# Staging the latent-attention projections in SBUF and running the projection pipeline a group further ahead

A Trainium2 kernel in raw Bass, reviewed for correctness before it was run.

## The reference

~~~python
import numpy as np
import jax
import jax.numpy as jnp
def _softmax(x, axis=-1):
    return jax.nn.softmax(x, axis=axis)
def _gelu(x):
    return jax.nn.gelu(x, approximate=True)
def _silu(x):
    return jax.nn.silu(x)
def _sigmoid(x):
    return jax.nn.sigmoid(x)
def _layernorm(x, axis=-1, eps=1e-05):
    m = jnp.mean(x, axis=axis, keepdims=True)
    v = jnp.var(x, axis=axis, keepdims=True)
    return (x - m) / jnp.sqrt(v + eps)
def _scatter_add(tgt, idx, src, axis=0):
    return tgt.at[idx].add(src)
def _segment_sum(src, seg, n):
    return jax.ops.segment_sum(src, seg, n)
kernel_name = 'mk_macaron_d1_jaxref_r8_ae5a44'
def setup_inputs(seed: int=0):
    np.random.seed(seed)
    _w = jnp.asarray
    def _L0_attn_setup():
        import jax, jax.numpy as jnp
        import numpy as np
        B, T, D = (2, 256, 128)
        H = 16
        HD = D // H
        DL = 64
        NR = 64
        EPS = 1.1920929e-07
        def _rms_norm(x, w):
            ms = jnp.mean(jnp.square(x), axis=-1, keepdims=True)
            return x * jax.lax.rsqrt(ms + EPS) * w
        key = jax.random.key(seed)
        ks = jax.random.split(key, 10)
        s = 0.02
        return {'x': jax.random.normal(ks[0], (B, T, D), dtype=jnp.float32), 'W_DQ': jax.random.normal(ks[1], (DL, HD), dtype=jnp.float32) * s, 'W_UQ': jax.random.normal(ks[2], (HD, DL), dtype=jnp.float32) * s, 'W_DKV': jax.random.normal(ks[3], (2 * DL, HD), dtype=jnp.float32) * s, 'W_UKV': jax.random.normal(ks[4], (2 * HD, 2 * DL), dtype=jnp.float32) * s, 'W_QR': jax.random.normal(ks[5], (NR, HD), dtype=jnp.float32) * s, 'W_KR': jax.random.normal(ks[6], (NR, HD), dtype=jnp.float32) * s, 'W_O': jax.random.normal(ks[7], (HD, HD), dtype=jnp.float32) * s, 'q_norm_w': jnp.ones((HD,), dtype=jnp.float32), 'k_norm_w': jnp.ones((HD,), dtype=jnp.float32)}
    _L0_attn_in = _L0_attn_setup()
    def _L0_ffn_setup():
        import jax, jax.numpy as jnp
        import numpy as np
        DIM = 128
        DEPTH = 2
        HEADS = 8
        DIM_HEAD = 64
        WINDOW = 64
        INNER = HEADS * DIM_HEAD
        HID = int(DIM * 4 * 2 / 3)
        B, N = (2, 1024)
        QK_SCALE = 8.0
        def shift_token(t):
            t1, t2 = jnp.split(t, 2, axis=-1)
            t2 = jnp.pad(t2, ((0, 0), (1, 0), (0, 0)))[:, :-1]
            return jnp.concatenate([t1, t2], axis=-1)
        def l2norm(t):
            return t / jnp.clip(jnp.linalg.norm(t, axis=-1, keepdims=True), 1e-12)
        def rotate_half(x):
            x1, x2 = jnp.split(x, 2, axis=-1)
            return jnp.concatenate([-x2, x1], axis=-1)
        def rotary_xpos(q, k):
            n = q.shape[-2]
            half_idx = jnp.arange(0, DIM_HEAD, 2, dtype=jnp.float32)
            inv_freq = 1.0 / 10000.0 ** (half_idx / DIM_HEAD)
            t = jnp.arange(n, dtype=jnp.float32)
            freqs = t[:, None] * inv_freq[None, :]
            freqs = jnp.concatenate([freqs, freqs], axis=-1)
            base = (half_idx + 0.4 * DIM_HEAD) / (1.4 * DIM_HEAD)
            power = (t - n // 2) / float(WINDOW // 2)
            scale = base[None, :] ** power[:, None]
            scale = jnp.concatenate([scale, scale], axis=-1)
            cos, sin = (jnp.cos(freqs), jnp.sin(freqs))
            q = q * cos * scale + rotate_half(q) * sin * scale
            k = k * cos / scale + rotate_half(k) * sin / scale
            return (q, k)
        def local_attention(q, k, v):
            b, h, n, d = q.shape
            w = n // WINDOW
            bq = q.reshape(b, h, w, WINDOW, d) * QK_SCALE
            bk = k.reshape(b, h, w, WINDOW, d)
            bv = v.reshape(b, h, w, WINDOW, d)
            def look_around(t):
                p = jnp.pad(t, ((0, 0), (0, 0), (1, 0), (0, 0), (0, 0)))
                return jnp.concatenate([p[:, :, :w], p[:, :, 1:]], axis=3)
            bk, bv = (look_around(bk), look_around(bv))
            bt = jnp.arange(n).reshape(w, WINDOW)
            btp = jnp.pad(bt, ((1, 0), (0, 0)), constant_values=-1)
            btk = jnp.concatenate([btp[:w], btp[1:]], axis=1)
            sim = jnp.einsum('bhwid,bhwjd->bhwij', bq, bk)
            i = bt[:, :, None]
            j = btk[:, None, :]
            mask = (i < j) | (i > j + WINDOW) | (j == -1)
            sim = jnp.where(mask, -jnp.finfo(sim.dtype).max, sim)
            attn = jax.nn.softmax(sim, axis=-1)
            out = jnp.einsum('bhwij,bhwjd->bhwid', attn, bv)
            return out.reshape(b, h, n, d)
        def _layer(x, wqkv, qs, ksc, wo, lg, lb, w1, b1, w2, b2):
            b, n, _ = x.shape
            h = shift_token(x)
            qkv = h @ wqkv
            q, k, v = jnp.split(qkv, 3, axis=-1)
            to_heads = lambda t: t.reshape(b, n, HEADS, DIM_HEAD).transpose(0, 2, 1, 3)
            q, k, v = (to_heads(q), to_heads(k), to_heads(v))
            q = l2norm(q) * qs
            k = l2norm(k) * ksc
            q, k = rotary_xpos(q, k)
            o = local_attention(q, k, v)
            o = o.transpose(0, 2, 1, 3).reshape(b, n, INNER)
            x = x + o @ wo
            h = shift_token(x)
            mu = h.mean(-1, keepdims=True)
            var = h.var(-1, keepdims=True)
            h = (h - mu) / jnp.sqrt(var + 1e-05) * lg + lb
            h = h @ w1 + b1
            a, g = jnp.split(h, 2, axis=-1)
            h = a * jax.nn.gelu(g, approximate=False)
            x = x + h @ w2 + b2
            return x
        key = jax.random.key(seed)
        ks = jax.random.split(key, 6)
        return {'x': jax.random.normal(ks[0], (B, N, DIM), jnp.float32), 'wqkv': jax.random.normal(ks[1], (DEPTH, DIM, 3 * INNER), jnp.float32) * 0.02, 'q_scale': jnp.ones((DEPTH, DIM_HEAD), jnp.float32), 'k_scale': jnp.ones((DEPTH, DIM_HEAD), jnp.float32), 'wo': jax.random.normal(ks[2], (DEPTH, INNER, DIM), jnp.float32) * 0.02, 'ln_g': jnp.ones((DEPTH, DIM), jnp.float32), 'ln_b': jnp.zeros((DEPTH, DIM), jnp.float32), 'w1': jax.random.normal(ks[3], (DEPTH, DIM, 2 * HID), jnp.float32) * 0.02, 'b1': jnp.zeros((DEPTH, 2 * HID), jnp.float32), 'w2': jax.random.normal(ks[4], (DEPTH, HID, DIM), jnp.float32) * 0.02, 'b2': jnp.zeros((DEPTH, DIM), jnp.float32)}
    _L0_ffn_in = _L0_ffn_setup()
    _d = {'L0_attn_x': _L0_attn_in['x'], 'L0_attn_W_DQ': _L0_attn_in['W_DQ'], 'L0_attn_W_UQ': _L0_attn_in['W_UQ'], 'L0_attn_W_DKV': _L0_attn_in['W_DKV'], 'L0_attn_W_UKV': _L0_attn_in['W_UKV'], 'L0_attn_W_QR': _L0_attn_in['W_QR'], 'L0_attn_W_KR': _L0_attn_in['W_KR'], 'L0_attn_W_O': _L0_attn_in['W_O'], 'L0_attn_q_norm_w': _L0_attn_in['q_norm_w'], 'L0_attn_k_norm_w': _L0_attn_in['k_norm_w'], 'L0_ffn_wqkv': _L0_ffn_in['wqkv'], 'L0_ffn_q_scale': _L0_ffn_in['q_scale'], 'L0_ffn_k_scale': _L0_ffn_in['k_scale'], 'L0_ffn_wo': _L0_ffn_in['wo'], 'L0_ffn_ln_g': _L0_ffn_in['ln_g'], 'L0_ffn_ln_b': _L0_ffn_in['ln_b'], 'L0_ffn_w1': _L0_ffn_in['w1'], 'L0_ffn_b1': _L0_ffn_in['b1'], 'L0_ffn_w2': _L0_ffn_in['w2'], 'L0_ffn_b2': _L0_ffn_in['b2']}
    _x0 = _d['L0_attn_x']
    _d['L0_attn_x'] = jax.random.normal(jax.random.fold_in(jax.random.key(seed), 1), (1, 2048, 128), dtype=_x0.dtype)
    del _x0
    return _d
def reference(L0_attn_x, L0_attn_W_DQ, L0_attn_W_UQ, L0_attn_W_DKV, L0_attn_W_UKV, L0_attn_W_QR, L0_attn_W_KR, L0_attn_W_O, L0_attn_q_norm_w, L0_attn_k_norm_w, L0_ffn_wqkv, L0_ffn_q_scale, L0_ffn_k_scale, L0_ffn_wo, L0_ffn_ln_g, L0_ffn_ln_b, L0_ffn_w1, L0_ffn_b1, L0_ffn_w2, L0_ffn_b2):
    def _L0_attn_ref(x, W_DQ, W_UQ, W_DKV, W_UKV, W_QR, W_KR, W_O, q_norm_w, k_norm_w):
        import jax, jax.numpy as jnp
        import numpy as np
        B, T, D = (2, 256, 128)
        H = 16
        HD = D // H
        DL = 64
        NR = 64
        EPS = 1.1920929e-07
        def _rms_norm(x, w):
            ms = jnp.mean(jnp.square(x), axis=-1, keepdims=True)
            return x * jax.lax.rsqrt(ms + EPS) * w
        b, t, d = x.shape
        scale = HD ** (-0.5)
        xh = x.reshape(b, t, H, HD).transpose(0, 2, 1, 3)
        c_q = jnp.einsum('bhtd,ld->bhtl', xh, W_DQ)
        q_c = jnp.einsum('bhtl,dl->bhtd', c_q, W_UQ)
        q_c_norm = _rms_norm(q_c, q_norm_w)
        q_r = jnp.einsum('bhtd,rd->bhtr', q_c_norm, W_QR)
        q = jnp.concatenate([q_c_norm, q_r], axis=-1)
        c_kv = jnp.einsum('bhtd,ld->bhtl', xh, W_DKV)
        kv = jnp.einsum('bhtl,dl->bhtd', c_kv, W_UKV)
        k_c, v_c = (kv[..., :HD], kv[..., HD:])
        k_c_norm = _rms_norm(k_c, k_norm_w)
        k_r = jnp.einsum('bhtd,rd->bhtr', xh, W_KR)
        k = jnp.concatenate([k_c_norm, k_r], axis=-1)
        scores = jnp.einsum('bhqd,bhkd->bhqk', q, k) * scale
        causal = jnp.triu(jnp.full((t, t), -jnp.inf, dtype=scores.dtype), k=1)
        attn = jax.nn.softmax(scores + causal, axis=-1)
        ctx = jnp.einsum('bhqk,bhkd->bhqd', attn, v_c)
        out = jnp.einsum('bhtd,od->bhto', ctx, W_O)
        return out.transpose(0, 2, 1, 3).reshape(b, t, d)
    def _L0_ffn_ref(x, wqkv, q_scale, k_scale, wo, ln_g, ln_b, w1, b1, w2, b2):
        import jax, jax.numpy as jnp
        import numpy as np
        DIM = 128
        DEPTH = 2
        HEADS = 8
        DIM_HEAD = 64
        WINDOW = 64
        INNER = HEADS * DIM_HEAD
        HID = int(DIM * 4 * 2 / 3)
        B, N = (2, 1024)
        QK_SCALE = 8.0
        def shift_token(t):
            t1, t2 = jnp.split(t, 2, axis=-1)
            t2 = jnp.pad(t2, ((0, 0), (1, 0), (0, 0)))[:, :-1]
            return jnp.concatenate([t1, t2], axis=-1)
        def l2norm(t):
            return t / jnp.clip(jnp.linalg.norm(t, axis=-1, keepdims=True), 1e-12)
        def rotate_half(x):
            x1, x2 = jnp.split(x, 2, axis=-1)
            return jnp.concatenate([-x2, x1], axis=-1)
        def rotary_xpos(q, k):
            n = q.shape[-2]
            half_idx = jnp.arange(0, DIM_HEAD, 2, dtype=jnp.float32)
            inv_freq = 1.0 / 10000.0 ** (half_idx / DIM_HEAD)
            t = jnp.arange(n, dtype=jnp.float32)
            freqs = t[:, None] * inv_freq[None, :]
            freqs = jnp.concatenate([freqs, freqs], axis=-1)
            base = (half_idx + 0.4 * DIM_HEAD) / (1.4 * DIM_HEAD)
            power = (t - n // 2) / float(WINDOW // 2)
            scale = base[None, :] ** power[:, None]
            scale = jnp.concatenate([scale, scale], axis=-1)
            cos, sin = (jnp.cos(freqs), jnp.sin(freqs))
            q = q * cos * scale + rotate_half(q) * sin * scale
            k = k * cos / scale + rotate_half(k) * sin / scale
            return (q, k)
        def local_attention(q, k, v):
            b, h, n, d = q.shape
            w = n // WINDOW
            bq = q.reshape(b, h, w, WINDOW, d) * QK_SCALE
            bk = k.reshape(b, h, w, WINDOW, d)
            bv = v.reshape(b, h, w, WINDOW, d)
            def look_around(t):
                p = jnp.pad(t, ((0, 0), (0, 0), (1, 0), (0, 0), (0, 0)))
                return jnp.concatenate([p[:, :, :w], p[:, :, 1:]], axis=3)
            bk, bv = (look_around(bk), look_around(bv))
            bt = jnp.arange(n).reshape(w, WINDOW)
            btp = jnp.pad(bt, ((1, 0), (0, 0)), constant_values=-1)
            btk = jnp.concatenate([btp[:w], btp[1:]], axis=1)
            sim = jnp.einsum('bhwid,bhwjd->bhwij', bq, bk)
            i = bt[:, :, None]
            j = btk[:, None, :]
            mask = (i < j) | (i > j + WINDOW) | (j == -1)
            sim = jnp.where(mask, -jnp.finfo(sim.dtype).max, sim)
            attn = jax.nn.softmax(sim, axis=-1)
            out = jnp.einsum('bhwij,bhwjd->bhwid', attn, bv)
            return out.reshape(b, h, n, d)
        def _layer(x, wqkv, qs, ksc, wo, lg, lb, w1, b1, w2, b2):
            b, n, _ = x.shape
            h = shift_token(x)
            qkv = h @ wqkv
            q, k, v = jnp.split(qkv, 3, axis=-1)
            to_heads = lambda t: t.reshape(b, n, HEADS, DIM_HEAD).transpose(0, 2, 1, 3)
            q, k, v = (to_heads(q), to_heads(k), to_heads(v))
            q = l2norm(q) * qs
            k = l2norm(k) * ksc
            q, k = rotary_xpos(q, k)
            o = local_attention(q, k, v)
            o = o.transpose(0, 2, 1, 3).reshape(b, n, INNER)
            x = x + o @ wo
            h = shift_token(x)
            mu = h.mean(-1, keepdims=True)
            var = h.var(-1, keepdims=True)
            h = (h - mu) / jnp.sqrt(var + 1e-05) * lg + lb
            h = h @ w1 + b1
            a, g = jnp.split(h, 2, axis=-1)
            h = a * jax.nn.gelu(g, approximate=False)
            x = x + h @ w2 + b2
            return x
        for l in range(DEPTH):
            x = _layer(x, wqkv[l], q_scale[l], k_scale[l], wo[l], ln_g[l], ln_b[l], w1[l], b1[l], w2[l], b2[l])
        return x
    x = L0_attn_x
    x = x + 0.5 * _L0_ffn_ref(_layernorm(x, axis=-1), L0_ffn_wqkv, L0_ffn_q_scale, L0_ffn_k_scale, L0_ffn_wo, L0_ffn_ln_g, L0_ffn_ln_b, L0_ffn_w1, L0_ffn_b1, L0_ffn_w2, L0_ffn_b2)
    x = x + _L0_attn_ref(_layernorm(x, axis=-1), L0_attn_W_DQ, L0_attn_W_UQ, L0_attn_W_DKV, L0_attn_W_UKV, L0_attn_W_QR, L0_attn_W_KR, L0_attn_W_O, L0_attn_q_norm_w, L0_attn_k_norm_w)
    x = x + 0.5 * _L0_ffn_ref(_layernorm(x, axis=-1), L0_ffn_wqkv, L0_ffn_q_scale, L0_ffn_k_scale, L0_ffn_wo, L0_ffn_ln_g, L0_ffn_ln_b, L0_ffn_w1, L0_ffn_b1, L0_ffn_w2, L0_ffn_b2)
    return x
_drawn_inputs = setup_inputs
def setup_inputs(seed=0):
    import zlib
    import numpy as np
    out = dict(_drawn_inputs(seed))
    spreads = {'L0_attn_q_norm_w': (1.0, 0.6),
     'L0_attn_k_norm_w': (1.0, 0.6),
     'L0_ffn_q_scale': (1.0, 0.6),
     'L0_ffn_k_scale': (1.0, 0.6),
     'L0_ffn_ln_g': (1.0, 0.6),
     'L0_ffn_ln_b': (0.0, 0.8),
     'L0_ffn_b1': (0.0, 0.8),
     'L0_ffn_b2': (0.0, 0.1)}
    factors = {'L0_attn_W_DQ': 8.0,
     'L0_attn_W_UQ': 26.204,
     'L0_attn_W_DKV': 8.0,
     'L0_attn_W_UKV': 8.0,
     'L0_attn_W_QR': 25.323,
     'L0_attn_W_KR': 8.0,
     'L0_attn_W_O': 8.0,
     'L0_ffn_wqkv': 3.463,
     'L0_ffn_wo': 3.438,
     'L0_ffn_w1': 5.293,
     'L0_ffn_w2': 5.209}
    for name, (base, spread) in spreads.items():
        noise = np.random.default_rng([zlib.crc32(name.encode()), seed]).standard_normal(out[name].shape)
        drawn = base * np.exp(spread * noise) if base else spread * noise
        out[name] = jnp.asarray(drawn.astype(out[name].dtype))
    for name, factor in factors.items():
        out[name] = (out[name] * factor).astype(out[name].dtype)
    return out
~~~

## The kernel before

This version passed the check below.

Parts that the change does not touch are left out, as marked.

~~~python
import numpy as np
from contextlib import ExitStack
import concourse.bass as bass
from concourse import mybir
def macaron_kernel(nc: bass.Bass, I: dict, out: bass.AP):
    f32 = mybir.dt.float32
    bf16 = mybir.dt.bfloat16
    ALU = mybir.AluOpType
    ACT = mybir.ActivationFunctionType
    AX = mybir.AxisListType
    P = 128
    NTOK, DIM = I["L0_attn_x"].shape[1:]
    T = NTOK // P
    DEPTH = I["L0_ffn_wqkv"].shape[0]
    HEADS, DH, WIN = 8, 64, 64
    INNER = HEADS * DH
    PAIRS = HEADS // 2
    HID = I["L0_ffn_w2"].shape[1]
    HC = -(-HID // P)
    HT_ = HC * P
    G = 4
    NG = T // G
    MH, HD = 16, 8
    MG = MH // 4
    VW = 16
    LN_EPS = 1e-5
    RMS_EPS = 1.1920929e-07
    MSCALE = HD ** -0.5
    with ExitStack() as ctx:
        def sb(name, shape, dt=f32):
            return ctx.enter_context(nc.sbuf_tensor(name, shape, dt))
        def sem(name):
            return ctx.enter_context(nc.semaphore(name))
# ... lines 34 to 96 left out
        s_qk = sem("qk")
        s_v = sem("v")
        s_q_Tev = sem("q_Tev")
        s_k_Tev = sem("k_Tev")
        s_prob_Tev = sem("prob_Tev")
        s_v_ev = sem("v_ev")
        s_x_copy = sem("x_copy")
        s_ln_done = sem("ln_done")
        s_hn_Tev = sem("hn_Tev")
        s_bd_uev = sem("bd_uev")
        s_bd_ready = sem("bd_ready")
        s_m_yTev = sem("m_yTev")
        s_m_qst = sem("m_qst")
        s_m_kz = sem("m_kz")
        s_a_max = sem("a_max")
        s_m_parts = sem("m_parts")
        s_c_out = sem("c_out")
        s_m_mrow = sem("m_mrow")
        s_b_exp = sem("b_exp")
        s_c_ev = sem("c_ev")
        s_c_zero = sem("c_zero")
        s_stored = sem("stored")
        s_dve_link = sem("dve_link")
        s_kz_zero = sem("kz_zero")
        s_m_KT = sem("m_KT")
        s_m_QT = sem("m_QT")
        s_m_normed = sem("m_normed")
        s_m_part = sem("m_part")
        s_m_proj_used = sem("m_proj_used")
        s_m_sd = sem("m_sd")
        s_m_vev = sem("m_vev")
        s_m_weighted = sem("m_weighted")
        s_mst_zero = sem("mst_zero")
        s_stk_zero = sem("stk_zero")
        s_v_one = sem("v_one")
        s_wqk_scaled = sem("wqk_scaled")
        xm = sb("xm", [P, T, DIM])
        xa = [sb("xa0", [P, T + 1, DIM]), sb("xa1", [P, T + 1, DIM])]
        wqkv = sb("wqkv", [P, DEPTH, 3 * INNER])
        wo = sb("wo", [P, DEPTH, PAIRS, DIM])
        w1 = sb("w1", [P, DEPTH, 2 * HT_])
        w2 = sb("w2", [P, DEPTH, HC, DIM])
        b1 = sb("b1", [P, DEPTH, 2 * HC])
        b2 = sb("b2", [P, DEPTH, DIM])
        lg = sb("lg", [P, DEPTH])
        lb = sb("lb", [P, DEPTH])
        qks = sb("qks", [P, DEPTH, 2, DH])
        ident = sb("ident", [P, P])
        identb = sb("identb", [P, P], bf16)
        shift = sb("shift", [P, 2, P])
        masks = sb("masks", [P, 5, P], bf16)
        wmask, cmask = masks[:, 0:3], masks[:, 3:5]
        nhalf = sb("nhalf", [P, 32])
        bd = sb("bd", [P, 4 * P])
        stat = sb("stat", [P, T, 6])
        mv = sb("mv", [P, T, 2])
        rstd = sb("rstd", [P, T])
        banks = ctx.enter_context(nc.psum_tensor("banks", [P, 8, 512], f32))
        psum = [banks[:, i, :] for i in range(8)]
        RING, BC = (0, 1, 2), 3
        psB = [4, 6]
        ARENA = 38400
# ... lines 159 to 189 left out
        pT = view([P, 2, PAIRS, P])
        oT = view([P, 2, PAIRS, P])
        hb = view([P, 2, G, DIM])
        xb2 = view([P, 2, G, DIM])
        hn = view([P, 2, G, DIM])
        hnT = view([P, 2, G * P])
        gl = view([P, HC, G * P])
        hid = view([P, HC, G * P])
        fst = view([P, 2, G, 6])
        fmv = view([P, 2, G, 2])
        fve = view([P, 2, G])
        frs = view([P, 2, G])
        ffn_words = at[0]
        spare = xa[1][:, 1:, :].rearrange("p t d -> p (t d)")
        bdw = spare[:, 0:8 * P].rearrange("p (n c) -> p n c", n=8)
        bdu = spare[:, 8 * P:9 * P]
        bdm = spare[:, 14 * P:15 * P]
        mask_in = spare[:, 9 * P:14 * P].rearrange("p (n c) -> p n c", n=5)
        yT = spare[:, 0:2 * G * P].rearrange("p (n c) -> p n c", n=2)
        mst = spare.bitcast(bf16).rearrange("p (n t c r) -> p n t c r", n=4, t=G, c=2)
        at[0] = 0
        kz = view([P, MH, NTOK], bf16)
        qst = view([P, MH // 2, NTOK], bf16)
        vv = view([P, T, MH, VW])
        shared = at[0]
        SW = MH * HD
        wqk = view([P, 2, SW])
        msq = view([P, G, 2 * SW])
        mss = view([P, G * 2 * MH])
        msd = view([P, G * 2 * MH])
        mrn = view([P, G * 2 * MH])
        mnt = view([P, G * 2 * MH])
        nb = view([P, 2, G, SW])
        stk = view([P, 2, G, MH, 8, HD], bf16)
        at[0] = shared
        mpart = view([P, MH, T, 4])
        nmx = view([P, 2, 2, G, 2])
        mr1 = view([P, 2, G, 2])
        pb = view([P, 4, 2, 512])
        cT = view([P, 512])
        rden = view([P, G, 4])
        cO = view([P, G * 4 * HD])
        tick = sb("tick", [P, 1])
        block = ctx.enter_context(nc.Block())
        NL = 2 * DEPTH
        QS = ((0, 1, 5), (2, 3), (6,))
        KS = ((3, 5, 6), (1, 2), (0,))
        MS = 4
        NQ = NTOK // 512
        CH_TABLES = NQ * MG // 2
        CH = [(g, q) for g in range(MG) for q in (range(NQ) if g % 2 == 0 else reversed(range(NQ)))]
        V_LAG, M_LAG, C_LAG = 3, 10, 5
        sched, a_units, s_units = [], [], []
        a_list = []
        for n, (g, q) in enumerate(CH):
            for k in range(4 * q, 4 * q + 4):
                for h in range(4):
# ... lines 247 to 329 left out
        NCONST = 16 * 7
        NWEIGHT = 16 * (2 * DEPTH - 1 + 2 + 2 + DEPTH + 1 + 4 * DEPTH + 2)
        @block.gpsimd
        def _(pool):
# ... lines 334 to 344 left out
            def copy_x(L, t):
                N = T * L + t
# ... lines 347 to 366 left out
            def layer(L):
# ... lines 368 to 373 left out
                for i in range(T + 2):
                    K = T * L + i
                    if i < T:
                        pool.wait_ge(s_rope_terms, 2 * K + 1)
                        nc.gpsimd.tensor_tensor(ra[:, 0:INNER], ra[:, 0:INNER], rb[:, 0:INNER], ALU.add).then_inc(s_rope_sum, 1)
                        pool.wait_ge(s_ssum, K + 1)
                        if K > 1:
                            pool.wait_ge(s_qk_scaled, 2 * (K - 1))
                        nc.gpsimd.tensor_tensor(rn[:, i % 2], ss[:, i % 2], nhalf[:, 0:16], ALU.pow).then_inc(s_qk_rnorm, 1)
                        pool.wait_ge(s_rope_terms, 2 * K + 2)
                        nc.gpsimd.tensor_tensor(ra[:, INNER:], ra[:, INNER:], rb[:, INNER:], ALU.add).then_inc(s_rope_sum, 1)
                        if i + 2 < T:
                            copy_x(L, i + 2)
# ... lines 387 to 389 left out
                for g in range(NG):
# ... lines 391 to 402 left out
                    nc.gpsimd.tensor_tensor(xb2[:, g % 2], xa[L % 2][:, 1 + G * g:1 + G * (g + 1), :],
                                            b2[:, L % DEPTH, :].unsqueeze(1).to_broadcast([P, G, DIM]), ALU.add).then_inc(s_x_bias, 1)
                    if g + 2 < NG:
                        h_rstd(L, g + 2)
# ... lines 407 to 420 left out
            for g in range(NG):
# ... lines 422 to 425 left out
                for a in range(2):
                    last = nc.gpsimd.tensor_tensor(nb[:, a], nb[:, a], wqk[:, a].unsqueeze(1).to_broadcast([P, G, SW]), ALU.mult)
                last.then_inc(s_m_weighted, 1)
            nc.gpsimd.memset(vv[:, :, :, HD:], 1.0).then_inc(s_v_one, 1)
            pool.wait_ge(s_m_proj, NG)
            nc.gpsimd.memset(mst.rearrange("p n t c r -> p (n t c r)").bitcast(f32), 0.0).then_inc(s_mst_zero, 1)
# ... lines 432 to 437 left out
        def _(act):
# ... lines 439 to 448 left out
            def right_ev(L, g):
                Gk = NG * L + g
                act.wait_ge(s_h_shift, Gk + 1)
                if Gk > 1:
                    act.wait_ge(s_h_norm, Gk - 1)
                sc.copy(hb[:, g % 2, :, DIM // 2:], psum[0][:, 0:G * 64].rearrange("p (t d) -> p t d", t=G)).then_inc(s_h_right, 1)
            def attend(L, k):
                i = k + 2
# ... lines 457 to 478 left out
                if 0 <= k:
                    act.wait_ge(s_prob_T, 2 * K + 1)
                    if K > 0:
                        act.wait_ge(s_pv0, K)
                    sc.copy(pT[:, 0].rearrange("p a b -> p (a b)"), psum[5]).then_inc(s_prob_Tev, 1)
                if 0 <= k + 1 < T:
                    act.wait_ge(s_q_T, K + 2)
# ... lines 486 to 489 left out
                    qsrc = psum[7].rearrange("p (c w q) -> p c w q", c=PAIRS, w=2)
                    sc.copy(qbd[0:64, :, :, 0:64], qsrc[0:64])
                    sc.copy(qbd[64:128, :, :, 64:128], qsrc[64:128]).then_inc(s_q_Tev, 1)
                if 0 <= k:
                    act.wait_ge(s_prob_T, 2 * K + 2)
                    if K > 0:
                        act.wait_ge(s_pv1, K)
                    sc.copy(pT[:, 1].rearrange("p a b -> p (a b)"), psum[6]).then_inc(s_prob_Tev, 1)
                    act.wait_ge(s_pv1, K + 1)
                    if K > 1:
                        act.wait_ge(s_proj, K - 1)
                    osrc = psum[4].rearrange("p (c q) -> p c q", c=PAIRS)
                    sc.copy(oT[0:64, k % 2, :, 64:128], osrc[0:64, :, 0:64])
                    sc.copy(oT[64:128, k % 2, :, 64:128], osrc[64:128, :, 64:128]).then_inc(s_o_ev1, 1)
                if 0 <= i + 1 < T:
                    n = i + 1
                    N = T * L + n
                    act.wait_ge(s_x_T, N + 1)
                    if N > 1:
                        act.wait_ge(s_v, N - 1)
                    sc.copy(hT[0:64, n % 2, 0:P], psum[6][0:64, 0:P])
                    if n > 0:
                        act.wait_ge(s_h_T, N)
                        sc.copy(hT[64:128, n % 2, 0:1], hT[64:128, (n - 1) % 2, P:P + 1])
                    else:
                        sc.copy(hT[64:128, 0, 0:1], xa[L % 2][64:128, 0, 0:1])
                    sc.copy(hT[64:128, n % 2, 1:P + 1], psum[6][64:128, 0:P]).then_inc(s_h_T, 1)
                if 0 <= k + 1 < T:
                    act.wait_ge(s_v, K + 2)
                    if K >= 0:
                        act.wait_ge(s_pv0, K + 1)
                    if K > 0:
                        act.wait_ge(s_pv1, K)
                    sc.copy(va[:, (k + 1) % 2], psum[2])
                    sc.copy(vm[0:64, (k + 1) % 2], psum[2][0:64])
                    sc.copy(vm[64:128, k % 2], psum[2][64:128]).then_inc(s_v_ev, 1)
            def layer(L):
                for k in range(-1 if L % DEPTH else -3, T):
# ... lines 528 to 530 left out
                    for h in range(HC):
                        u = HC * (NG * L + g) + h
                        act.wait_ge(s_ff_up, 2 * u + 1)
                        if u >= HC:
                            act.wait_ge(s_ff_hid, u - HC + 1)
                        sc.activation(gl[:, h], psum[2 + 2 * (u % 2)], ACT.Gelu,
                                      bias=b1[:, L % DEPTH, HC + h:HC + h + 1]).then_inc(s_ff_gelu, 1)
                        if h == 0 and g + 1 < NG:
                            norm_ev(L, g + 1)
                        if h == 0 and g == NG - 1 and ahead:
                            attend(L + 1, -3)
                        if h == 1 and g + 2 < NG:
                            right_ev(L, g + 2)
                if ahead:
                    attend(L + 1, -2)
            def bd_maps():
                act.wait_ge(s_bd_u, 1)
                sc.copy(bdu, psum[6][:, 0:P]).then_inc(s_bd_uev, 1)
            act.wait_ge(s_all_in, 1)
            bd_maps()
            for L in range(DEPTH):
                layer(L)
            act.wait_ge(s_mla_free, 1)
            def y_ev(g):
                act.wait_ge(s_m_yT, g + 1)
                if g > 1:
                    act.wait_ge(s_m_proj, g - 1)
                sc.copy(yT[:, g % 2], psum[0]).then_inc(s_m_yTev, 1)
            def project_ev(g):
                act.wait_ge(s_m_proj, g + 1)
                if g > 0:
                    act.wait_ge(s_m_ms, g)
                sc.activation(msq[:], banks[:, 4:8, 0:2 * SW], ACT.Square).then_inc(s_m_sq, 1)
                sc.copy(vv[:, G * g:G * (g + 1), :, 0:HD], banks[:, 4:8, 3 * SW:].rearrange("p t (h d) -> p t h d", h=MH)).then_inc(s_m_vev, 1)
                act.wait_ge(s_m_ms, g + 1)
                if g > 0:
                    act.wait_ge(s_m_rms, g)
                sc.activation(msd[:], mss[:], ACT.Sqrt).then_inc(s_m_sd, 1)
            def stack_copies(g):
                q, k = (stk[:, a].rearrange("p t h s d -> p (t h) s d") for a in range(2))
                if g == 0:
                    act.wait_ge(s_stk_zero, 2)
                act.wait_ge(s_m_part, 3 * g + 1)
                sc.copy(q[:, :, 0:2, :], q[:, :, 5:6, :].to_broadcast([P, G * MH, 2, HD]))
                sc.copy(k[:, :, 3:7:3, :], k[:, :, 5:6, :].to_broadcast([P, G * MH, 2, HD]))
                act.wait_ge(s_m_part, 3 * g + 2)
                sc.copy(q[:, :, 3, :], q[:, :, 2, :])
                sc.copy(k[:, :, 1, :], k[:, :, 2, :])
                act.wait_ge(s_m_part, 3 * g + 3)
                sc.copy(q[:, :, 6, :], nb[:, 0].rearrange("p t (h d) -> p (t h) d", h=MH))
                sc.copy(k[:, :, 0, :], nb[:, 1].rearrange("p t (h d) -> p (t h) d", h=MH)).then_inc(s_m_stk, 1)
            def q_stack_ev(g):
                for t in range(G):
                    k = G * g + t
                    act.wait_ge(s_m_QT, k + 1)
                    sc.copy(qst[:, :, k * P:(k + 1) * P], psum[1].bitcast(bf16).rearrange("p (c t) -> p c t", c=MH // 2)).then_inc(s_m_qst, 1)
            y_ev(0)
            project_ev(0)
            y_ev(1)
            for g in range(NG):
                stack_copies(g)
                if g + 1 < NG:
                    project_ev(g + 1)
                if g + 2 < NG:
                    y_ev(g + 2)
                q_stack_ev(g)
            for ev, n in sched:
                if ev == "M":
                    g, q = CH[n]
                    act.wait_ge(s_m_mT, n + 1)
                    src = ring_bank[ev, n].bitcast(bf16).rearrange("p (t c q) -> p c t q", t=G, c=2)
                    for r in (8 * MS, 64 + 8 * MS):
                        last = sc.copy(qst[r:r + HD, 2 * g:2 * g + 2, 512 * q:512 * (q + 1)].rearrange("p c (t q) -> p c t q", t=G),
                                       src[r:r + HD])
                    last.then_inc(s_m_mrow, 1)
                elif ev == "S":
                    ch, j, hp = s_units[n]
                    w = 512 - max(0, P * (j - 4 * CH[ch][1]))
                    act.wait_ge(s_b_score, n + 1)
                    if n > 3:
                        act.wait_ge(s_b_pv, n - 3)
                    sc.activation(pb[:, n % 4, :, 0:w], banks[:, psB[n % 2]:psB[n % 2] + 2, 0:w], ACT.Exp).then_inc(s_b_exp, 1)
                elif ev == "E":
                    act.wait_ge(s_b_pv, v_last[n] + 1)
                    if n > 0:
                        act.wait_ge(s_c_T, n)
                    sc.copy(cT[:], psum[BC]).then_inc(s_c_ev, 1)
            for L in range(DEPTH, NL):
                layer(L)
        @block.vector
        def _(dve):
            ve = nc.vector
            own = [0]
            def link(ins):
                own[0] += 1
                ins.then_inc(s_dve_link, 1)
                dve.wait_ge(s_dve_link, own[0])
            def ln_stats(i, g):
# ... lines 629 to 636 left out
                ts = slice(G * g, G * (g + 1))
                ve.tensor_scalar(mv[:, ts, 1], mv[:, ts, 1], LN_EPS, None, ALU.add).then_inc(s_ln_var, 1)
            def ln_apply(i, g):
                dve.wait_ge(s_ln_rstd, i + 1)
                for t in range(G * g, G * (g + 1)):
                    last = ve.tensor_scalar(xa[0][:, t + 1, :], xm[:, t, :], mv[:, t, 0:1], rstd[:, t:t + 1], ALU.subtract, ALU.mult)
                last.then_inc(s_ln_done, 1)
            def tables(L, tiles):
                sc_ = qks[:, L % DEPTH]
                for t in tiles:
                    ve.tensor_tensor(rts[:, t, 0], rot[:, t, 0], sc_, ALU.mult)
                    ve.tensor_tensor(rts[:, t, 1, :, 0:32], rot[:, t, 1, :, 0:32], sc_[:, :, 32:64], ALU.mult)
                    last = ve.tensor_tensor(rts[:, t, 1, :, 32:64], rot[:, t, 1, :, 32:64], sc_[:, :, 0:32], ALU.mult)
                link(last)
            def rope(L, i, a):
                src = psum[a].rearrange("p (h d) -> p h d", h=HEADS)
                o1 = ra[:, a * INNER:(a + 1) * INNER].rearrange("p (h d) -> p h d", h=HEADS)
                o2 = rb[:, a * INNER:(a + 1) * INNER].rearrange("p (h d) -> p h d", h=HEADS)
                tc, ts = (rts[:, i, f, a, :].unsqueeze(1).to_broadcast([P, HEADS, DH]) for f in range(2))
                ve.tensor_tensor(o1, src, tc, ALU.mult)
                ve.tensor_tensor(o2[:, :, 0:32], src[:, :, 32:64], ts[:, :, 0:32], ALU.mult)
                return ve.tensor_tensor(o2[:, :, 32:64], src[:, :, 0:32], ts[:, :, 32:64], ALU.mult)
            def scaled(L, t, a):
                Kt = T * L + t
# ... lines 661 to 665 left out
                ve.tensor_tensor(qk[:, half].rearrange("p (h d) -> p h d", h=HEADS), ra[:, half].rearrange("p (h d) -> p h d", h=HEADS),
                                 rn[:, t % 2, 8 * a:8 * a + 8].unsqueeze(2).to_broadcast([P, HEADS, DH]), ALU.mult).then_inc(s_qk_scaled, 1)
            def normalised(L, t, w):
                dve.wait_ge(s_p_exp, 2 * (T * L + t) + w + 1)
                link(ve.reciprocal(rs[:, w, :], sm[:, w, :]))
                ve.tensor_tensor(prob[:, w], prob[:, w], rs[:, w, :].unsqueeze(2).to_broadcast([P, PAIRS, P]), ALU.mult).then_inc(s_p_norm, 1)
            def attend(L, k):
                i = k + 2
# ... lines 674 to 687 left out
                if 0 <= k - 1:
                    dve.wait_ge(s_proj, K)
                    xt = xa[L % 2][:, k, :]
                    ve.tensor_tensor(xt, psum[7][:, 0:DIM], xt, ALU.add).then_inc(s_attn_add, 1)
                if 0 <= k < T:
                    normalised(L, k, 1)
                if i < T:
# ... lines 695 to 699 left out
                    if Ki > 1:
                        dve.wait_ge(s_qk_rnorm, Ki - 1)
                    link(ve.tensor_reduce(ss[:, i % 2, :], sqb[:].rearrange("p (h d) -> p h d", h=16), AX.X, ALU.add))
                    ve.tensor_scalar(ss[:, i % 2, :], ss[:, i % 2, :], 1e-24, None, ALU.max).then_inc(s_ssum, 1)
                elif k < T:
# ... lines 705 to 721 left out
            def stats(L, g):
# ... lines 723 to 732 left out
                link(last)
                ve.tensor_scalar(fve[:, g % 2, :], fmv[:, g % 2, :, 1], LN_EPS, None, ALU.add).then_inc(s_h_stats, 1)
            def norm(L, g):
                Gk = NG * L + g
# ... lines 737 to 739 left out
                for t in range(G):
                    last = ve.tensor_scalar(hn[:, g % 2, t, :], hb[:, g % 2, t, :], fmv[:, g % 2, t, 0:1], frs[:, g % 2, t:t + 1], ALU.subtract, ALU.mult)
                last.then_inc(s_h_norm, 1)
            def ff_out(L, g):
                Gk = NG * L + g
                dve.wait_ge(s_ff_down, Gk + 1)
                dve.wait_ge(s_x_bias, Gk + 1)
                ve.tensor_tensor(xa[(L + 1) % 2][:, 1 + G * g:1 + G * (g + 1), :], psum[7].rearrange("p (t d) -> p t d", t=G), xb2[:, g % 2], ALU.add).then_inc(s_ff_out, 1)
            def part_end(L, g):
                dve.wait_ge(s_ff_out, NG * L + g + 1)
                ts = slice(G * g, G * (g + 1))
                last = ve.scalar_tensor_tensor(xm[:, ts, :], xa[0][:, 1 + G * g:1 + G * (g + 1), :], 0.5, xm[:, ts, :], ALU.mult, ALU.add)
                if L == DEPTH - 1:
                    link(last)
# ... lines 754 to 756 left out
            def layer(L):
# ... lines 758 to 771 left out
                for g in range(NG):
                    Gk = NG * L + g
                    for h in range(HC):
# ... lines 775 to 777 left out
                        if Gk > 0:
                            dve.wait_ge(s_ff_down, Gk)
                        ve.scalar_tensor_tensor(hid[:, h], psum[3 + 2 * (u % 2)], b1[:, L % DEPTH, h:h + 1], gl[:, h], ALU.add, ALU.mult).then_inc(s_ff_hid, 1)
                        if h == 0 and g > 0:
                            ff_out(L, g - 1)
# ... lines 783 to 811 left out
            for g in range(NG):
                ln_apply(g, g)
            dve.wait_ge(s_bd_prod, 1)
            for m in range(4):
                last = ve.tensor_tensor(bd[:, m * P:(m + 1) * P], psum[7][:, m * P:(m + 1) * P], bdm, ALU.mult)
            last.then_inc(s_bd_ready, 1)
            for L in range(DEPTH):
                layer(L)
            ve.memset(tick[:], 0.0).then_inc(s_mla_free, 1)
            dve.wait_ge(s_mla_free, 1)
            ve.memset(psum[BC], 0.0).then_inc(s_c_zero, 1)
            dve.wait_ge(s_wqk_in, 32)
            ve.tensor_scalar(wqk[:, 0, :], wqk[:, 0, :], MSCALE, None, ALU.mult).then_inc(s_wqk_scaled, 1)
            def mean_square(g):
                dve.wait_ge(s_m_sq, g + 1)
                link(ve.tensor_reduce(mss[:], msq[:].rearrange("p t (h d) -> p (t h) d", d=HD), AX.X, ALU.add))
                ve.tensor_scalar(mss[:], mss[:], 1.0 / HD, RMS_EPS, ALU.mult, ALU.add).then_inc(s_m_ms, 1)
            def normalise(g):
                dve.wait_ge(s_m_sd, g + 1)
                link(ve.reciprocal(mrn[:], msd[:]))
                link(ve.tensor_tensor(mnt[:], mrn[:], mrn[:], ALU.mult))
                link(ve.tensor_tensor(mnt[:], mnt[:], mss[:], ALU.mult))
                link(ve.tensor_scalar(mnt[:], mnt[:], -0.5, 1.5, ALU.mult, ALU.add))
                ve.tensor_tensor(mrn[:], mrn[:], mnt[:], ALU.mult).then_inc(s_m_rms, 1)
                dve.wait_ge(s_m_rms, g + 1)
                if g > 0:
                    dve.wait_ge(s_m_stk, g)
                r = mrn[:].rearrange("p (t a h) -> p a t h", t=G, a=2)
                dve.wait_ge(s_m_vev, g + 1)
                for a in range(2):
                    for t in range(G):
                        last = ve.tensor_tensor(nb[:, a, t].rearrange("p (h d) -> p h d", h=MH),
                                                banks[:, 4 + t, a * SW:(a + 1) * SW].rearrange("p (h d) -> p h d", h=MH),
                                                r[:, a, t].unsqueeze(2).to_broadcast([P, MH, HD]), ALU.mult)
                last.then_inc(s_m_normed, 1)
            def add_rotary(g):
                dve.wait_ge(s_m_weighted, g + 1)
                ve.tensor_tensor(nb[:, 1], banks[:, 4:8, 2 * SW:3 * SW], nb[:, 1], ALU.add).then_inc(s_m_proj_used, 1)
                dve.wait_ge(s_m_proj_used, g + 1)
            def parts(g):
                if g > 0:
                    dve.wait_ge(s_m_KT, G * g)
                else:
                    dve.wait_ge(s_stk_zero, 2)
                rest = nb[:].rearrange("p a t (h d) -> p (a t h) d", h=MH)
                slots = stk[:].rearrange("p a t h s d -> p (a t h) s d")
                ve.tensor_copy(slots[:, :, 5, :], rest).then_inc(s_m_part, 1)
                dve.wait_ge(s_m_part, 3 * g + 1)
                link(ve.tensor_tensor(rest, rest, slots[:, :, 5, :], ALU.subtract))
                ve.tensor_copy(slots[:, :, 2, :], rest).then_inc(s_m_part, 1)
                dve.wait_ge(s_m_part, 3 * g + 2)
                ve.tensor_tensor(rest, rest, slots[:, :, 2, :], ALU.subtract).then_inc(s_m_part, 1)
            def k_stack_ev(g, tiles):
                dve.wait_ge(s_kz_zero, g + 1)
                for t in tiles:
                    k = G * g + t
                    dve.wait_ge(s_m_KT, k + 1)
                    src = psum[2 + t % 2].bitcast(bf16).rearrange("p (c t) -> p c t", c=MH // 2)
                    kzv = kz[:, :, k * P:(k + 1) * P].rearrange("p (c a) t -> p a c t", a=2)
                    ve.tensor_copy(kzv[0:64, 0], src[0:64])
                    ve.tensor_copy(kzv[64:128, 1], src[64:128]).then_inc(s_m_kz, 1)
            mean_square(0)
            normalise(0)
            add_rotary(0)
            for g in range(NG):
                parts(g)
                if g + 1 < NG:
                    mean_square(g + 1)
                k_stack_ev(g, range(0, G // 2))
                if g + 1 < NG:
                    normalise(g + 1)
                k_stack_ev(g, range(G // 2, G))
                if g + 1 < NG:
                    add_rotary(g + 1)
            for ev, n in sched:
                if ev == "A":
                    ch, k, h, c = a_units[n]
                    w = min(512, P * (k + 1) - 512 * c)
                    dve.wait_ge(s_a_score, n + 1)
                    ve.tensor_reduce(mpart[:, 4 * CH[ch][0] + h, k, c:c + 1], ring_bank[ev, n][:, 0:w], AX.X, ALU.max).then_inc(s_a_max, 1)
                elif ev == "P":
                    g, q = CH[n]
                    dve.wait_ge(s_a_max, max(i for i, u in enumerate(a_units) if u[0] == n) + 1)
                    nx = nmx[:, n % 2]
                    link(ve.tensor_reduce(nx.rearrange("p a t c -> p c a t"), mpart[:, 4 * g:4 * g + 4, 4 * q:4 * q + 4, 0:q + 1].rearrange("p (c a) t n -> p c a t n", a=2),
                                          AX.X, ALU.max, negate=True))
                    if n == 0:
                        dve.wait_ge(s_mst_zero, 1)
                    if n > 3:
                        dve.wait_ge(s_m_mT, n - 3)
                    dst = mst[:, n % 4].rearrange("p t c (a r) -> p a t c r", a=2)[:, :, :, :, 8 * MS:8 * MS + 3]
                    link(ve.tensor_copy(dst[:, :, :, :, 0], nx))
                    link(ve.tensor_tensor(mr1[:], nx, dst[:, :, :, :, 0], ALU.subtract))
                    link(ve.tensor_copy(dst[:, :, :, :, 1], mr1[:]))
                    link(ve.tensor_tensor(mr1[:], mr1[:], dst[:, :, :, :, 1], ALU.subtract))
                    ve.tensor_copy(dst[:, :, :, :, 2], mr1[:]).then_inc(s_m_parts, 1)
                elif ev == "C":
                    hg, q = CH[n]
                    dve.wait_ge(s_c_T, n + 1)
                    src = ring_bank[ev, n].rearrange("p (t h c) -> p t h c", t=G, h=4)
                    link(ve.reciprocal(rden[:], src[:, :, :, HD]))
                    link(ve.tensor_tensor(cO[:].rearrange("p (t h d) -> p t h d", t=G, h=4), src[:, :, :, 0:HD],
                                          rden[:].unsqueeze(3).to_broadcast([P, G, 4, HD]), ALU.mult))
                    xt = xm[:, G * q:G * (q + 1), 4 * HD * hg:4 * HD * (hg + 1)]
                    ve.tensor_tensor(xt, xt, cO[:].rearrange("p (t d) -> p t d", t=G), ALU.add).then_inc(s_c_out, 1)
                    i = n - NQ * (MG - 1)
                    if i >= 0:
# ... lines 919 to 930 left out
        def _(pe):
            te = nc.tensor
            def attend(L, k):
                i = k + 2
                K, Ki = T * L + k, T * L + i
                if 0 <= k < T:
# ... lines 937 to 941 left out
                    for w in range(2):
                        if w and i < T:
                            pe.wait_ge(s_h_T, Ki + 1)
                        mask = wmask[:, 1 if w else (2 if k == 0 else 0), :].unsqueeze(1).to_broadcast([P, PAIRS, P])
                        te.matmul(psum[5 + w], identb[:], mask, start=True, stop=False, skip_group_check=True)
                        for p in range(PAIRS):
# ... lines 948 to 1084 left out
                        up(L, g, h)
                if ahead:
                    attend(L + 1, -2)
                down(L, NG - 1)
                if not ahead:
                    pe.wait_ge(s_ff_out, NG * (L + 1))
            pe.wait_ge(s_all_in, 1)
            UQ, DQ, UK, DKV, QR, KR, UV, WO = range(8)
            te.matmul(psum[6][:, 0:P], bdw[:, UV, :], bdw[:, WO, :], start=True, stop=True).then_inc(s_bd_u, 1)
            te.matmul(psum[7][:, 0:P], bdw[:, DQ, :], bdw[:, UQ, :], start=True, stop=True)
            te.matmul(psum[7][:, P:2 * P], bdw[:, DKV, :], bdw[:, UK, :], start=True, stop=True)
            te.matmul(psum[7][:, 2 * P:3 * P], bdw[:, KR, :], bdw[:, QR, :], start=True, stop=True)
            pe.wait_ge(s_bd_uev, 1)
            te.matmul(psum[7][:, 3 * P:], bdw[:, DKV, :], bdu, start=True, stop=True).then_inc(s_bd_prod, 1)
            pe.wait_ge(s_bd_ready, 1)
            for L in range(DEPTH):
                layer(L)
            pe.wait_ge(s_mla_free, 1)
            def y_T(g):
                pe.wait_ge(s_ln_done, NG + g + 1)
                if g > 0:
                    pe.wait_ge(s_m_yTev, g)
                for t in range(G):
                    last = te.transpose(psum[0][:, t * P:(t + 1) * P], xa[0][:, 1 + G * g + t, :], ident[:])
                last.then_inc(s_m_yT, 1)
            def project(g):
                pe.wait_ge(s_m_yTev, g + 1)
                if g > 0:
                    pe.wait_ge(s_m_proj_used, g)
                for t in range(G):
                    last = te.matmul(psum[4 + t], yT[:, g % 2, t * P:(t + 1) * P], bd[:], start=True, stop=True)
                last.then_inc(s_m_proj, 1)
            def stack_T(g):
                pe.wait_ge(s_m_stk, g + 1)
                for t in range(G):
                    k = G * g + t
                    for a in range(2):
                        if a == 0 and k > 0:
                            pe.wait_ge(s_m_qst, k)
                        if a == 1 and k > 1:
                            pe.wait_ge(s_m_kz, k - 1)
                        bank = psum[1 if a == 0 else 2 + t % 2].bitcast(bf16)
                        for c in range(MH // 2):
                            src = stk[:, a, t, 2 * c:2 * c + 2].rearrange("p h s d -> p (h s d)")
                            last = te.transpose(bank[:, c * P:(c + 1) * P], src, identb[:])
                        last.then_inc(s_m_KT if a else s_m_QT, 1)
            y_T(0)
            project(0)
            y_T(1)
            for g in range(NG):
                if g + 1 < NG:
                    project(g + 1)
                if g + 2 < NG:
                    y_T(g + 2)
                stack_T(g)
            pe.wait_ge(s_m_qst, T)
            pe.wait_ge(s_m_kz, T)
            for ev, n in sched:
                if ev in "AMC":
                    before, m = ring_before[ev, n]
                    if before == "A":
                        pe.wait_ge(s_a_max, m + 1)
                    elif before == "M":
                        pe.wait_ge(s_m_mrow, m + 1)
                    elif before == "C":
                        pe.wait_ge(s_c_out, m + 1)
                    bank = ring_bank[ev, n]
                if ev == "A":
                    ch, k, h, c = a_units[n]
                    hd = 4 * CH[ch][0] + h
                    w = min(512, P * (k + 1) - 512 * c)
                    diag = c == k // 4
                    ins = te.matmul(bank[:, 0:w], qst[:, hd // 2, k * P:(k + 1) * P], kz[:, hd, 512 * c:512 * c + w],
                                    start=True, stop=not diag, skip_group_check=True)
                    if diag:
                        ins = te.matmul(bank[:, w - P:w], identb[:], cmask[:, 0, :], start=False, stop=True, skip_group_check=True)
                    ins.then_inc(s_a_score, 1)
                elif ev == "M":
                    pe.wait_ge(s_m_parts, n + 1)
                    for t in range(G):
                        for c in range(2):
                            last = te.transpose(bank.bitcast(bf16)[:, (2 * t + c) * P:(2 * t + c + 1) * P],
# ... lines 1167 to 1185 left out
                elif ev == "V":
# ... lines 1187 to 1195 left out
                    for h in (2 * hp, 2 * hp + 1):
                        last = te.matmul(psum[BC][32 * h:32 * h + VW, lo:512], vv[:, j, 4 * g + h, :],
                                         pb[:, n % 4, h % 2, 0:512 - lo],
                                         start=j == 0, stop=j == 4 * q + 3, skip_group_check=True)
# ... lines 1200 to 1208 left out
_DATA = ['L0_attn_x', 'L0_ffn_wqkv', 'L0_ffn_q_scale', 'L0_ffn_k_scale', 'L0_ffn_wo', 'L0_ffn_ln_g', 'L0_ffn_ln_b',
         'L0_ffn_w1', 'L0_ffn_b1', 'L0_ffn_w2', 'L0_ffn_b2']
def constants(ntok):
    P, DH, WIN, HEADS = 128, 64, 64, 8
    T = ntok // P
# ... lines 1214 to 1223 left out
    BIG = np.float32(-1e30)
# ... lines 1225 to 1242 left out
def kernel(**inputs):
# ... lines 1244 to 1249 left out
    def factor(w, heads):
        w = np.tile(w, (1, heads))
# ... lines 1252 to 1256 left out
    a["m_qn"] = np.tile(g["q_norm_w"], 16)
    a["m_kn"] = np.tile(g["k_norm_w"], 16)
    arrays, I = {}, {}
    for name, v in a.items():
        v = np.ascontiguousarray(v)
        arrays[name] = v
        I[name] = nc.dram_tensor(name, v.shape, mybir.dt.from_np(v.dtype), kind="ExternalInput").ap()
    out = nc.dram_tensor("out", a["L0_attn_x"].shape, mybir.dt.float32, kind="ExternalOutput").ap()
# ... lines 1265 to 1268 left out
~~~

## The change

The prologue of the latent attention projects four token groups into PSUM banks 4–7, and the Vector engine used to read those banks until the rotary add released them. The change has the Scalar engine copy the q, k and rotary columns into an SBUF buffer, `mqkg`, so PE may project the next group as soon as that copy is done. The Scalar, Vector and PE programs are reordered so that squares, root and projection for later groups run ahead of the stacking of the current one. Normalisation then takes one wide Vector instruction per operand instead of four.

~~~diff
--- before.py
+++ after.py
@@ -121,11 +121,12 @@
         s_m_KT = sem("m_KT")
         s_m_QT = sem("m_QT")
         s_m_normed = sem("m_normed")
         s_m_part = sem("m_part")
-        s_m_proj_used = sem("m_proj_used")
+        s_m_qkg_used = sem("m_qkg_used")
         s_m_sd = sem("m_sd")
-        s_m_vev = sem("m_vev")
+        s_m_qkg = sem("m_qkg")
+        s_m_v_in = sem("m_v_in")
         s_m_weighted = sem("m_weighted")
         s_mst_zero = sem("mst_zero")
         s_stk_zero = sem("stk_zero")
         s_v_one = sem("v_one")
@@ -214,8 +215,9 @@
         shared = at[0]
         SW = MH * HD
         wqk = view([P, 2, SW])
         msq = view([P, G, 2 * SW])
+        mqkg = view([P, G, 3 * SW])
         mss = view([P, G * 2 * MH])
         msd = view([P, G * 2 * MH])
         mrn = view([P, G * 2 * MH])
         mnt = view([P, G * 2 * MH])
@@ -555,14 +557,19 @@
                 act.wait_ge(s_m_yT, g + 1)
                 if g > 1:
                     act.wait_ge(s_m_proj, g - 1)
                 sc.copy(yT[:, g % 2], psum[0]).then_inc(s_m_yTev, 1)
-            def project_ev(g):
+            def squares(g):
                 act.wait_ge(s_m_proj, g + 1)
                 if g > 0:
                     act.wait_ge(s_m_ms, g)
                 sc.activation(msq[:], banks[:, 4:8, 0:2 * SW], ACT.Square).then_inc(s_m_sq, 1)
-                sc.copy(vv[:, G * g:G * (g + 1), :, 0:HD], banks[:, 4:8, 3 * SW:].rearrange("p t (h d) -> p t h d", h=MH)).then_inc(s_m_vev, 1)
+                sc.copy(vv[:, G * g:G * (g + 1), :, 0:HD], banks[:, 4:8, 3 * SW:].rearrange("p t (h d) -> p t h d", h=MH)).then_inc(s_m_v_in, 1)
+            def qkg_copy(g):
+                if g > 0:
+                    act.wait_ge(s_m_qkg_used, g)
+                sc.copy(mqkg[:], banks[:, 4:8, 0:3 * SW]).then_inc(s_m_qkg, 1)
+            def root(g):
                 act.wait_ge(s_m_ms, g + 1)
                 if g > 0:
                     act.wait_ge(s_m_rms, g)
                 sc.activation(msd[:], mss[:], ACT.Sqrt).then_inc(s_m_sd, 1)
@@ -584,17 +591,26 @@
                     k = G * g + t
                     act.wait_ge(s_m_QT, k + 1)
                     sc.copy(qst[:, :, k * P:(k + 1) * P], psum[1].bitcast(bf16).rearrange("p (c t) -> p c t", c=MH // 2)).then_inc(s_m_qst, 1)
             y_ev(0)
-            project_ev(0)
+            squares(0)
+            qkg_copy(0)
             y_ev(1)
+            root(0)
+            squares(1)
+            y_ev(2)
+            qkg_copy(1)
             for g in range(NG):
+                if g + 1 < NG:
+                    root(g + 1)
                 stack_copies(g)
-                if g + 1 < NG:
-                    project_ev(g + 1)
                 if g + 2 < NG:
-                    y_ev(g + 2)
+                    squares(g + 2)
+                if g + 3 < NG:
+                    y_ev(g + 3)
                 q_stack_ev(g)
+                if g + 2 < NG:
+                    qkg_copy(g + 2)
             for ev, n in sched:
                 if ev == "M":
                     g, q = CH[n]
                     act.wait_ge(s_m_mT, n + 1)
@@ -836,19 +852,18 @@
                 dve.wait_ge(s_m_rms, g + 1)
                 if g > 0:
                     dve.wait_ge(s_m_stk, g)
                 r = mrn[:].rearrange("p (t a h) -> p a t h", t=G, a=2)
-                dve.wait_ge(s_m_vev, g + 1)
+                dve.wait_ge(s_m_qkg, g + 1)
                 for a in range(2):
-                    for t in range(G):
-                        last = ve.tensor_tensor(nb[:, a, t].rearrange("p (h d) -> p h d", h=MH),
-                                                banks[:, 4 + t, a * SW:(a + 1) * SW].rearrange("p (h d) -> p h d", h=MH),
-                                                r[:, a, t].unsqueeze(2).to_broadcast([P, MH, HD]), ALU.mult)
+                    last = ve.tensor_tensor(nb[:, a].rearrange("p t (h d) -> p t h d", h=MH),
+                                            mqkg[:, :, a * SW:(a + 1) * SW].rearrange("p t (h d) -> p t h d", h=MH),
+                                            r[:, a].unsqueeze(3).to_broadcast([P, G, MH, HD]), ALU.mult)
                 last.then_inc(s_m_normed, 1)
             def add_rotary(g):
                 dve.wait_ge(s_m_weighted, g + 1)
-                ve.tensor_tensor(nb[:, 1], banks[:, 4:8, 2 * SW:3 * SW], nb[:, 1], ALU.add).then_inc(s_m_proj_used, 1)
-                dve.wait_ge(s_m_proj_used, g + 1)
+                ve.tensor_tensor(nb[:, 1], mqkg[:, :, 2 * SW:], nb[:, 1], ALU.add).then_inc(s_m_qkg_used, 1)
+                dve.wait_ge(s_m_qkg_used, g + 1)
             def parts(g):
                 if g > 0:
                     dve.wait_ge(s_m_KT, G * g)
                 else:
@@ -860,11 +875,11 @@
                 link(ve.tensor_tensor(rest, rest, slots[:, :, 5, :], ALU.subtract))
                 ve.tensor_copy(slots[:, :, 2, :], rest).then_inc(s_m_part, 1)
                 dve.wait_ge(s_m_part, 3 * g + 2)
                 ve.tensor_tensor(rest, rest, slots[:, :, 2, :], ALU.subtract).then_inc(s_m_part, 1)
-            def k_stack_ev(g, tiles):
+            def k_stack_ev(g):
                 dve.wait_ge(s_kz_zero, g + 1)
-                for t in tiles:
+                for t in range(G):
                     k = G * g + t
                     dve.wait_ge(s_m_KT, k + 1)
                     src = psum[2 + t % 2].bitcast(bf16).rearrange("p (c t) -> p c t", c=MH // 2)
                     kzv = kz[:, :, k * P:(k + 1) * P].rearrange("p (c a) t -> p a c t", a=2)
@@ -873,15 +888,14 @@
             mean_square(0)
             normalise(0)
             add_rotary(0)
             for g in range(NG):
+                if g + 1 < NG:
+                    mean_square(g + 1)
                 parts(g)
                 if g + 1 < NG:
-                    mean_square(g + 1)
-                k_stack_ev(g, range(0, G // 2))
-                if g + 1 < NG:
                     normalise(g + 1)
-                k_stack_ev(g, range(G // 2, G))
+                k_stack_ev(g)
                 if g + 1 < NG:
                     add_rotary(g + 1)
             for ev, n in sched:
                 if ev == "A":
@@ -1109,9 +1123,9 @@
                 last.then_inc(s_m_yT, 1)
             def project(g):
                 pe.wait_ge(s_m_yTev, g + 1)
                 if g > 0:
-                    pe.wait_ge(s_m_proj_used, g)
+                    pe.wait_ge(s_m_qkg, g)
                 for t in range(G):
                     last = te.matmul(psum[4 + t], yT[:, g % 2, t * P:(t + 1) * P], bd[:], start=True, stop=True)
                 last.then_inc(s_m_proj, 1)
             def stack_T(g):
@@ -1130,13 +1144,15 @@
                         last.then_inc(s_m_KT if a else s_m_QT, 1)
             y_T(0)
             project(0)
             y_T(1)
+            project(1)
+            y_T(2)
             for g in range(NG):
-                if g + 1 < NG:
-                    project(g + 1)
                 if g + 2 < NG:
-                    y_T(g + 2)
+                    project(g + 2)
+                if g + 3 < NG:
+                    y_T(g + 3)
                 stack_T(g)
             pe.wait_ge(s_m_qst, T)
             pe.wait_ge(s_m_kz, T)
             for ev, n in sched:
~~~

## The check

The check is the build for the chip, then a run in the instruction-level simulator with its race detector on. The run must end, and the outputs must be finite and agree with the reference within bounds. The ways it can end:

A. it passes
B. a data race: two accesses to the same memory (SBUF, PSUM or DRAM) that nothing orders, a PSUM bank conflict among them
C. a semaphore race: a wait that different increments can meet, or an increment or clear that is not ordered with a wait and can change what the wait sees
D. deadlock or hang: instructions wait on each other for ever, whether the build finds the cycle, the simulator stops, or the run times out
E. NaN or inf turns up in an output or on the way
F. wrong values: finite, but they differ from the reference by more than the check allows
G. a read of memory that was never written or still holds another tile's data, or an access out of bounds
H. the build refuses the kernel: no space, an operand or instruction that the hardware rules do not allow, or a check of the builder such as low-precision accumulation
I. the chip stops the program with an error

## The review, before the run

Sizes: T = 16, G = 4, NG = 4, SW = 128.

**Deadlock (the largest reordering).**
- ACT: y0, sq0, copy0, y1, root0, sq1, y2, copy1. Then come root1, stack0, sq2, y3, qst0, copy2; root2, stack1, sq3, qst1, copy3; root3, stack2, qst2; stack3, qst3.
- PE: yT0, proj0, yT1, proj1, yT2, proj2, yT3, stackT0, proj3, stackT1, stackT2, stackT3.
- DVE: ms0, norm0, rot0, ms1, parts0, norm1, kst0, rot1, ms2, and so on.

The tight waits:
- proj1 needs `s_m_qkg` ≥ 1 and `s_m_yTev` ≥ 2. Both come from ACT before root0.
- proj2 needs copy1, which needs `s_m_qkg_used` ≥ 1 from rot0. rot0 needs Pool's first weighting and no later PE work.
- root1 now precedes stack0 and needs `s_m_ms` ≥ 2. `mean_square(g + 1)` was moved before `parts(g)`, so this is met.
- norm1 needs root1, stack0 and copy1, all earlier on ACT than `q_stack_ev(0)`. kst0 is therefore reached, and stackT0's wait for `s_m_kz` ≥ 1 at k = 2 is met.
- copy2 needs rot1, which follows kst0. proj3 needs copy2, which follows qst0; stackT0 is already issued by then.
- sq3 needs proj3, which precedes stackT1. The last trips skip the guarded calls correctly.

Each new semaphore has one incrementing engine. `s_m_qkg` and `s_m_qkg_used` both end at 4, and the largest waits on them are 4 and 3.

**PSUM banks 4–7.** ACT alone reads them now: Square, the `vv` copy, then `qkg_copy`. PE's `pe.wait_ge(s_m_qkg, g)` waits for the last of the three for group g−1. ACT is FIFO, and the passing version already signals only the last of a run of copies. The attention phase reuses these banks after `s_m_qst` ≥ T, which follows copy3.

**mqkg.** ACT rewrites it after `act.wait_ge(s_m_qkg_used, g)`. That increment is on the rotary add, the last reader, and normalise's reads precede it through Pool's weighting. DVE reads after `s_m_qkg` ≥ g+1.

**mss, msd, msq, mrn, nb.**
- `mean_square(g+1)` overwrites `mss` after `normalise(g)`, which waited on `s_m_sd`, so root(g) has read it.
- `msd` is guarded by `s_m_rms`, `msq` by `s_m_ms`, and `nb` by `s_m_stk`.
- Same-engine read-after-write on DVE needs a wait or an explicit drain; the Trainium skill's "VectorE: DVE Perf Modes" states that the DRAIN after every DVE op does not make it safe. The `link` calls and the wait after the rotary add remain.

**yT and psum[0].** y2 needs proj0 and y3 needs proj1; both waits are present. y_T waits for the previous `s_m_yTev`.

**vv.** `s_m_v_in` has no visible waiter. The V matmuls are still ordered, since PE waits for later ACT increments in `s_m_qst`.

**Arena.** kz, qst and vv take 28672 words. The phase-one views now take 256+1024+1536+512+1024+4096 = 8448, total 37120 of 38400. `pb`, at shared+1072 to +5168, covers `mqkg`, `nb` and part of `stk`. Its writes follow PE scores, which follow `s_m_kz` ≥ T. `stk` newly reaches words 35584–37120. Any FFN view there lies in the last 2816 words of the arena, which can only hold `gl`, `hid` and the small statistics, all rewritten before use.

**Shapes.** `nb[:, a]`, the `mqkg` slice and `r[:, a].unsqueeze(3)` all become [128, 4, 16, 8]. The broadcast scale needs three free dimensions: steps 32, 1, 0. The Trainium skill's "DVE: scalar operands, raw-bit mode, write accounting and state across instructions" gives tensor_tensor three 3-D patterns, and partitions are counted separately. The add takes three [128, 4, 128] operands.

**Numerics.** An fp32 copy is added; the arithmetic is unchanged.

Least trusted: the three-free-dimension multiply, and Pool's hidden lines before the weighting, which must not depend on later PE work. The passing order had similar needs there.

Chances: A 0.88, B 0.03, C 0.01, D 0.03, E 0.005, F 0.015, G 0.01, H 0.015, I 0.005.

Forecast: A

## The result

The version passed the check.

## Why

No run above leaves part of this change out. The pass settles the whole, and the reasons below are read from the code.

**Progress of three reordered engines.** The most delicate placement is `qkg_copy(g + 2)` after `q_stack_ev(g)` on ACT.
- The third group's copy waits on `act.wait_ge(s_m_qkg_used, g)`, here 2. That is the rotary add of group 1.
- On DVE that add follows `k_stack_ev(0)`, which waits for `s_m_KT` up to 4.
- PE reaches that count only through `pe.wait_ge(s_m_qst, k)`, which `q_stack_ev(0)` feeds.

With the copy before `q_stack_ev(g)`, the waiter on ACT would stand in front of the increments that PE needs. ACT would wait for DVE, DVE for PE, and PE for ACT. That variant was not run.

On PE, `project(g + 2)` stands before `stack_T(g)`. In trip 0 it needs `s_m_qkg` ≥ 2, and both copies precede ACT's loop. In trip 1 it needs 3; that copy depends on `stack_T(0)`, which PE has already issued.

On DVE, `normalise(g + 1)` stands before `k_stack_ev(g)`. It needs `root(g + 1)`, `stack_copies(g)` and `qkg_copy(g + 1)`. All three precede `q_stack_ev(g)` on ACT, so neither engine holds the other.

**PSUM banks 4 to 7.** The square, the `vv` copy and the `mqkg` copy are now the only readers in this prologue, all on ACT. PE overwrites the banks after `pe.wait_ge(s_m_qkg, g)`, which counts the last of the three. A wait on `s_m_v_in` instead would let PE write while the `mqkg` copy still reads; not run.

**The single `mqkg` buffer.** Its last reader in each group is the add carrying `.then_inc(s_m_qkg_used, 1)`, and ACT waits for it before rewriting. Moving that increment to the normalising multiply would free the rotary columns too early; not run.

**Small buffers.** `squares(g)` waits for `s_m_ms` ≥ g before rewriting `msq`. `root(g)` waits for `s_m_rms` ≥ g before rewriting `msd`. `mean_square(g + 1)` rewrites `mss` only after `normalise(g)`, which had waited on `s_m_sd`. `nb` is still held by `dve.wait_ge(s_m_stk, g)`.

**yT.** `y_ev(2)` and `y_ev(3)` need `s_m_proj` ≥ 1 and ≥ 2, so the half being rewritten has been consumed.

**Space and shape.** The new view moves the end of `stk` from 35584 to 37120 words, below `ARENA = 38400`. The merged multiply is [128, 4, 16, 8] on every operand, with scale steps 32, 1 and 0.

**What is not settled.** Pool's waits before the weighting, and the waits before the V matmuls, lie in lines left out above. They must agree with the new order, since the check passed, but how they do so cannot be quoted. The pass says nothing about speed.

## On a chip

PE's release of banks 4 to 7 rests on the increment of ACT's last read covering its two earlier reads. The Trainium skill's "PSUM — Partial Sum Buffer" calls the ScalarE queue strict FIFO and has an engine-attached increment fire on that instruction's completion, but states nothing on earlier reads of the same engine. Nothing shown measures that on a chip. In the version before, DVE's waits on `s_m_sq` and `s_m_vev` covered ACT's two reads of these banks one by one; it relied on the same kind of step elsewhere, as where one increment follows two copies out of `psum[7]`.

## The review in hindsight

The forecast was right. The deciding step was writing out the order of ACT, PE and DVE trip by trip and placing each wait on another engine against it. In particular, "copy2 needs rot1, which follows kst0. proj3 needs copy2, which follows qst0; stackT0 is already issued by then" closes a loop where a different placement would hang.

One small statement is inexact and one can be misread. The review says of `s_m_qkg` and `s_m_qkg_used` that "the largest waits on them are 4 and 3". DVE itself runs `dve.wait_ge(s_m_qkg_used, g + 1)`, so the largest wait on the second is also 4. The total is 4, so nothing changes.

It also names the move of `mean_square(g + 1)` as the reason `root1` can proceed. That holds in the new order, but progress does not need the move. With the old place after `parts(g)`, `parts(0)` waits, apart from DVE's own increments, only for `s_stk_zero`. `parts(1)` waits for `s_m_KT` ≥ 4, whose needs all come before `root(2)` on ACT. By the lines above, that move bears on overlap rather than on progress; neither order was tried apart.

## What to carry to other kernels

When a change runs several in-order engines further ahead, write out each engine's program for every trip and check that no wait stands in front of an increment which the awaited engine needs to get there. When a PSUM bank is released through a staging copy, the release must cover every read of the bank, on each engine that reads it, and a staging buffer that is rewritten needs its own release that covers every read of it. Recount the arena when a view is inserted, since the views laid out after it, up to the next reset of the offset, move into words that other phases may own.
